# A change to a kernel

A Trainium2 kernel in Tile for eight cores. Each change is traced through the code before it is run; then its result is given, and at the end why.

## The reference

~~~python
import numpy as np
import jax
import jax.numpy as jnp
def _softmax(x, axis=-1):
    return jax.nn.softmax(x, axis=axis)
def _gelu(x):
    return jax.nn.gelu(x, approximate=True)
def _silu(x):
    return jax.nn.silu(x)
def _sigmoid(x):
    return jax.nn.sigmoid(x)
def _layernorm(x, axis=-1, eps=1e-05):
    m = jnp.mean(x, axis=axis, keepdims=True)
    v = jnp.var(x, axis=axis, keepdims=True)
    return (x - m) / jnp.sqrt(v + eps)
def _scatter_add(tgt, idx, src, axis=0):
    return tgt.at[idx].add(src)
def _segment_sum(src, seg, n):
    return jax.ops.segment_sum(src, seg, n)
kernel_name = 'mk_macaron_d1_jaxref_r8_82bf64'
def setup_float32(seed: int=0):
    np.random.seed(seed)
    _w = jnp.asarray
    def _L0_attn_setup():
        import jax, jax.numpy as jnp
        import numpy as np
        GAMMA = 0.96875
        H = 128
        B = 4
        L = 256
        key = jax.random.key(0)
        k0, k1, k2, k3, k4 = jax.random.split(key, 5)
        x = jax.random.normal(k0, (B, L, H), dtype=jnp.float32)
        weight_q = jax.random.normal(k1, (H, H), dtype=jnp.float32) / H
        weight_k = jax.random.normal(k2, (H, H), dtype=jnp.float32) / H
        weight_v = jax.random.normal(k3, (H, H), dtype=jnp.float32) / H
        theta = jax.random.normal(k4, (H,), dtype=jnp.float32) / H
        return {'x': x, 'weight_q': weight_q, 'weight_k': weight_k, 'weight_v': weight_v, 'theta': theta}
    _L0_attn_in = _L0_attn_setup()
    def _L0_ffn_setup():
        import jax, jax.numpy as jnp
        import numpy as np
        B, S, D, H, E, F, K = (2, 128, 128, 16, 8, 512, 2)
        EPS = 1e-05
        def _layernorm(x, g, b):
            mu = jnp.mean(x, axis=-1, keepdims=True)
            var = jnp.mean(jnp.square(x - mu), axis=-1, keepdims=True)
            return (x - mu) * jax.lax.rsqrt(var + EPS) * g + b
        key = jax.random.key(0)
        ks = jax.random.split(key, 12)
        w = lambda k, shape: jax.random.normal(k, shape, dtype=jnp.float32) * 0.02
        return {'x': jax.random.normal(ks[0], (B, S, D), dtype=jnp.float32), 'ln1_g': jnp.ones((D,), jnp.float32), 'ln1_b': jnp.zeros((D,), jnp.float32), 'ln2_g': jnp.ones((D,), jnp.float32), 'ln2_b': jnp.zeros((D,), jnp.float32), 'Wq': w(ks[1], (D, D)), 'Wk': w(ks[2], (D, D)), 'Wv': w(ks[3], (D, D)), 'Wo': w(ks[4], (D, D)), 'Wg': w(ks[5], (D, E)), 'W1': w(ks[6], (E, D, F)), 'b1': jnp.zeros((E, F), jnp.float32), 'W2': w(ks[7], (E, F, D)), 'b2': jnp.zeros((E, D), jnp.float32)}
    _L0_ffn_in = _L0_ffn_setup()
    _d = {'L0_attn_x': _L0_attn_in['x'], 'L0_attn_weight_q': _L0_attn_in['weight_q'], 'L0_attn_weight_k': _L0_attn_in['weight_k'], 'L0_attn_weight_v': _L0_attn_in['weight_v'], 'L0_attn_theta': _L0_attn_in['theta'], 'L0_ffn_ln1_g': _L0_ffn_in['ln1_g'], 'L0_ffn_ln1_b': _L0_ffn_in['ln1_b'], 'L0_ffn_ln2_g': _L0_ffn_in['ln2_g'], 'L0_ffn_ln2_b': _L0_ffn_in['ln2_b'], 'L0_ffn_Wq': _L0_ffn_in['Wq'], 'L0_ffn_Wk': _L0_ffn_in['Wk'], 'L0_ffn_Wv': _L0_ffn_in['Wv'], 'L0_ffn_Wo': _L0_ffn_in['Wo'], 'L0_ffn_Wg': _L0_ffn_in['Wg'], 'L0_ffn_W1': _L0_ffn_in['W1'], 'L0_ffn_b1': _L0_ffn_in['b1'], 'L0_ffn_W2': _L0_ffn_in['W2'], 'L0_ffn_b2': _L0_ffn_in['b2']}
    _x0 = _d['L0_attn_x']
    _d['L0_attn_x'] = jax.random.normal(jax.random.fold_in(jax.random.key(0), 1), (4, 1024, 128), dtype=_x0.dtype)
    del _x0
    return _d
def reference_float32(L0_attn_x, L0_attn_weight_q, L0_attn_weight_k, L0_attn_weight_v, L0_attn_theta, L0_ffn_ln1_g, L0_ffn_ln1_b, L0_ffn_ln2_g, L0_ffn_ln2_b, L0_ffn_Wq, L0_ffn_Wk, L0_ffn_Wv, L0_ffn_Wo, L0_ffn_Wg, L0_ffn_W1, L0_ffn_b1, L0_ffn_W2, L0_ffn_b2):
    def _L0_attn_ref(x, weight_q, weight_k, weight_v, theta):
        import jax, jax.numpy as jnp
        import numpy as np
        GAMMA = 0.96875
        H = 128
        B = 4
        L = 256
        Bb, Ll, Hh = x.shape
        dt = x.dtype
        seq = jnp.arange(1, Ll + 1, dtype=dt)
        zero = jnp.asarray(0.0, dtype=dt)
        thetas = jnp.exp(zero * seq[:, None] * theta[None, :])
        theta_conj = thetas
        q = jnp.matmul(x, weight_q) * thetas[None]
        k = jnp.matmul(x, weight_k) * theta_conj[None]
        v = jnp.matmul(x, weight_v)
        n = jnp.arange(Ll)
        diff = n[:, None] - n[None, :]
        D = jnp.where(diff >= 0, jnp.asarray(GAMMA, dt) ** diff.astype(dt), jnp.zeros((), dt))
        scores = jnp.einsum('bid,bjd->bij', q, k) * D[None]
        return jnp.einsum('bij,bjd->bid', scores, v)
    def _L0_ffn_ref(x, ln1_g, ln1_b, ln2_g, ln2_b, Wq, Wk, Wv, Wo, Wg, W1, b1, W2, b2):
        import jax, jax.numpy as jnp
        import numpy as np
        B, S, D, H, E, F, K = (2, 128, 128, 16, 8, 512, 2)
        EPS = 1e-05
        def _layernorm(x, g, b):
            mu = jnp.mean(x, axis=-1, keepdims=True)
            var = jnp.mean(jnp.square(x - mu), axis=-1, keepdims=True)
            return (x - mu) * jax.lax.rsqrt(var + EPS) * g + b
        Bb, Ss, Dd = x.shape
        Dh = Dd // H
        h = _layernorm(x, ln1_g, ln1_b)
        q = (h @ Wq).reshape(Bb, Ss, H, Dh)
        k = (h @ Wk).reshape(Bb, Ss, H, Dh)
        v = (h @ Wv).reshape(Bb, Ss, H, Dh)
        scores = jnp.einsum('bqhd,bkhd->bhqk', q, k) / jnp.sqrt(jnp.float32(Dh))
        attn = jax.nn.softmax(scores, axis=-1)
        ctx = jnp.einsum('bhqk,bkhd->bqhd', attn, v).reshape(Bb, Ss, Dd)
        x = x + ctx @ Wo
        m = _layernorm(x, ln2_g, ln2_b)
        xt = m.reshape(-1, Dd)
        T = xt.shape[0]
        probs = jax.nn.softmax(xt @ Wg, axis=-1)
        wts, idx = jax.lax.top_k(probs, K)
        wts = wts / jnp.sum(wts, axis=-1, keepdims=True)
        h1 = jax.nn.gelu(jnp.einsum('td,edf->etf', xt, W1) + b1[:, None, :])
        ye = jnp.einsum('etf,efd->etd', h1, W2) + b2[:, None, :]
        sel = ye[idx, jnp.arange(T)[:, None], :]
        moe_out = jnp.sum(wts[..., None] * sel, axis=1).reshape(Bb, Ss, Dd)
        return x + moe_out
    x = L0_attn_x
    x = x + 0.5 * _L0_ffn_ref(_layernorm(x, axis=-1), L0_ffn_ln1_g, L0_ffn_ln1_b, L0_ffn_ln2_g, L0_ffn_ln2_b, L0_ffn_Wq, L0_ffn_Wk, L0_ffn_Wv, L0_ffn_Wo, L0_ffn_Wg, L0_ffn_W1, L0_ffn_b1, L0_ffn_W2, L0_ffn_b2)
    x = x + _L0_attn_ref(_layernorm(x, axis=-1), L0_attn_weight_q, L0_attn_weight_k, L0_attn_weight_v, L0_attn_theta)
    x = x + 0.5 * _L0_ffn_ref(_layernorm(x, axis=-1), L0_ffn_ln1_g, L0_ffn_ln1_b, L0_ffn_ln2_g, L0_ffn_ln2_b, L0_ffn_Wq, L0_ffn_Wk, L0_ffn_Wv, L0_ffn_Wo, L0_ffn_Wg, L0_ffn_W1, L0_ffn_b1, L0_ffn_W2, L0_ffn_b2)
    return x
_drawn_inputs = setup_float32
def setup_float32(seed=0):
    import zlib
    import numpy as np
    out = dict(_drawn_inputs(seed))
    spreads = {'L0_ffn_ln1_g': (1.0, 0.6),
     'L0_ffn_ln1_b': (0.0, 0.8),
     'L0_ffn_ln2_g': (1.0, 0.6),
     'L0_ffn_ln2_b': (0.0, 0.737),
     'L0_ffn_b1': (0.0, 0.799),
     'L0_ffn_b2': (0.0, 0.444)}
    factors = {'L0_ffn_Wq': 8.0, 'L0_ffn_Wk': 8.0, 'L0_ffn_Wv': 8.0, 'L0_ffn_Wo': 8.0, 'L0_ffn_W1': 3.011}
    for name, (base, spread) in spreads.items():
        noise = np.random.default_rng([zlib.crc32(name.encode()), seed]).standard_normal(out[name].shape)
        drawn = base * np.exp(spread * noise) if base else spread * noise
        out[name] = jnp.asarray(drawn.astype(out[name].dtype))
    for name, factor in factors.items():
        out[name] = (out[name] * factor).astype(out[name].dtype)
    return out
def setup_inputs():
    return {k: jnp.asarray(v).astype(jnp.bfloat16) for k, v in setup_float32(0).items()}
def reference(**inputs):
    out = reference_float32(**{k: v.astype(jnp.float32) for k, v in inputs.items()})
    return jax.tree.map(lambda v: v.astype(jnp.bfloat16), out)
~~~

## The kernel

This version passes the check below. Parts that the changes do not touch are left out, as marked.

~~~python
# ... lines 1 to 6 stand in the diff
FR = mybir.dt.float32r
BF = mybir.dt.bfloat16
I32 = mybir.dt.int32
AF = mybir.ActivationFunctionType
ALU = mybir.AluOpType
AX = mybir.AxisListType
ET = mybir.EngineType
PSUM = bass.MemoryType.PSUM
EPS = 1e-5
GAMMA = 0.96875
SHIFT = 40.0
RL_LO, RL_HI = 1e-36, 1e30
NE = 8
def input_shard_spec():
    return {"L0_attn_x": (("core_a", "core_b"), None, None)}
def _consts():
# ... lines 23 to 29 stand in the diff
        dk.append(np.where(diff >= 0, GAMMA ** np.maximum(diff, 0).astype(np.float64), 0.0))
    grow = np.broadcast_to((GAMMA ** (i256 + 1.0))[None, :], (128, 256))
    aug = (p % 32 == 8).astype(np.float64)[:, None]
# ... lines 33 to 45 stand in the diff
    def later(self, delta, fn):
        self.seq += 1
        self.pend.append((self.step + delta, self.seq, fn))
    def chain(self, delta, fns, gap=2):
        def link(k):
            fns[k]()
            if k + 1 < len(fns):
                self.later(gap, lambda: link(k + 1))
        self.later(delta, lambda: link(0))
# ... lines 55 to 65 left out
    def run(self, items):
        n = len(items)
        def front(ix):
            ix = [items[i] for i in ix if i < n]
            for h in range(2):
                for it in ix:
                    it.front(h)
            for it in ix:
                it.act()
        front([0])
        front([1])
        self.due()
        front([2])
        if isinstance(items[0], self.serial):
            for i in range(n):
                front([i + 3])
                items[i].back(0)
                items[i].back(1)
                items[i].end()
                self.step += 1
                self.due()
            return
        for i in range(1, n + 1, 2):
            front([i + 2, i + 3])
            ix = [items[k] for k in (i - 1, i) if k < n]
            for h in range(2):
                for it in ix:
                    it.back(h)
            for it in ix:
                it.end()
            self.step += 2
            self.due()
# ... lines 98 to 107 stand in the diff
    mm = T.matmul
    with contextlib.ExitStack() as st:
# ... lines 110 to 119 stand in the diff
        xin = [cp.tile([128, 2, 128], BF, name=f"xin{c}") for c in range(4)]
# ... lines 121 to 149 stand in the diff
        wg = cp.tile([128, 8], BF, name="wg")
        nc.sync.dma_start(out=wg[:], in_=I["ffn_Wg"][:, :])
        b1 = cp.tile([1, NE, 512], BF, name="b1")
# ... lines 153 to 164 stand in the diff
            load_w(nc.sync, n)
        coef = cp.tile([128, 3], F32, name="coef")
        nc.sync.dma_start(out=coef[:], in_=coef_d[bass.ds(own, 1), :, :].rearrange("o p f -> p (o f)"))
# ... lines 168 to 180 stand in the diff
        wgp = cp.tile([128, 8], FR, name="wgp")
        pt_ = cp.tile([128, 128], BF, name="pmat")
        amat = cp.tile([128, 128], BF, name="amat")
        row127 = cp.tile([1, 128], BF, name="row127")
        V.memset(row127[:], 0.0)
        V.memset(row127[:, 127:128], 1.0)
        def stats(x, tag):
            bst = wk.tile([128, 2, 6], F32, tag="bst" + tag, name="bst")
            mv = wk.tile([128, 2, 2], F32, tag="mv" + tag, name="mv")
            for t in range(2):
                V.bn_stats(bst[:, t, :], x[:, t, :])
                V.bn_aggr(mv[:, t, :], bst[:, t, :])
            return mv
        def rstd(mv, tag, forms):
            n = 2 * len(forms)
            vv = wk.tile([128, n], F32, tag="vv" + tag, name="vv")
            r = wk.tile([128, n], F32, tag="r" + tag, name="r")
            for k, (a, b) in enumerate(forms):
                V.tensor_scalar(vv[:, 2 * k:2 * k + 2], mv[:, :, 1], a, b, ALU.mult, ALU.add)
            G.tensor_tensor(r[:], vv[:], mhalf.broadcast_to([128, n]), op=ALU.pow)
            return r
        ONE, TWO = (1.0, EPS), (1.0 + EPS, EPS * EPS)
        def normalize(dst, x, mv, r):
            for t in range(2):
                V.tensor_scalar(dst[:, t, :], x[:, t, :], mv[:, t, 0:1], r[:, t:t + 1], ALU.subtract, ALU.mult)
        def transp(n, fp):
            p = misc([128, 256], n.dtype, "pT")
            for t in range(2):
                T.transpose(p[:, 128 * t:128 * t + 128], n[:, t, :], idf if fp else idb[:])
            return p
        def exchange(src, dst, pat):
            with tc.collective(replica_groups=groups, shared_outs=[dst], sems=1) as cc:
                inc = cc.remote_dma_broadcast_einops(dst, src, remote_sem=cc.sems[0], repeat=pat)
                cc.wait_inc(cc.sems[0], inc, acquire=[dst])
        def proj_kq(g, c, hT):
            p = misc([128, 2, 256], name="pkq")
            mm(p[:, 0, :], wkp[:, g].rearrange("p h c -> p (h c)"), hT, start=True, stop=True)
            mm(p[:, 1, :], wqp[:, g].rearrange("p h c -> p (h c)"), hT, start=True, stop=True)
            V.tensor_scalar(KT[g][c][:], p[:, 0, :], kb, None, ALU.add)
            V.tensor_scalar(QT[g][c][:], p[:, 1, :], 8.0 ** -0.5, qb, ALU.mult, ALU.add)
        def proj_k(g, c, hT):
            p = misc([128, 256], name="pk")
            mm(p[:], wkp[:, g].rearrange("p h c -> p (h c)"), hT, start=True, stop=True)
            V.tensor_scalar(KT[g][c][:], p[:], kb, None, ALU.add)
        def proj_v(c, hT):
            p = misc([128, 2, 128], name="pv_")
            for t in range(2):
                mm(p[:, t, :], hT[:, 128 * t:128 * t + 128], wvr[:], start=(t == 0), stop=True, skip_group_check=True)
            V.tensor_copy(vaug[c][:, :, :, 0:8], p[:].rearrange("p t (h d) -> p t h d", d=8))
        pipe = Pipe()
        pipe.serial = ()
        class FFN:
            def __init__(self, f):
                self.f = f
                t = lambda n, shape, dt, **k: [wk.tile(shape, dt, tag=f"{n}{c}", name=f"{n}{f}{c}", **k) for c in range(2)]
                self.acc = t("acc", [128, 2, 128], F32)
# ... lines 237 to 243 stand in the diff
                self.__dict__.update(locals())
            def front(self, h):
                if h == 0:
                    self.sp = ps.tile([128, 2, 2, 256], F32, tag="S", bufs=3, name="sp")
                for j in range(2):
                    r = 32 * (2 * self.hp + j)
                    mm(self.sp[:, j, h, :], KT[self.g][self.ch][r:r + 9, 128 * h:128 * h + 128], QT[self.g][self.c][r:r + 9, :],
                       start=True, stop=True)
            def act(self):
                self.pt = wk.tile([128, 2, 2, 256], BF, tag="pt", bufs=5, name="pt")
                S.activation(self.pt[:], self.sp[:], AF.Exp)
            def back(self, h):
                F, g = self.F, self.g
                if self.first and h == 0 and self.hp == 0:
                    F.pv = ps.tile([128, 256], F32, tag="pv", name="pv")
                for j in range(2):
                    hd = 2 * self.hp + j
                    mm(F.pv[32 * hd:32 * hd + 32, :], vaug[self.ch][:, h, 4 * g + hd, :], self.pt[:, j, h, :],
                       start=(self.first and h == 0), stop=(self.last and h == 1), skip_group_check=True)
            def end(self):
                if not (self.last and self.hp == 1):
# ... lines 265 to 271 stand in the diff
                    V.tensor_tensor(u[:], F.pv[:], prev[:], op=ALU.add)
# ... lines 273 to 291 stand in the diff
                for g in range(4):
                    for k, ch in enumerate(chs):
                        for hp in range(2):
                            items.append(Att(F, c, g, ch, hp, k == 0, k == len(chs) - 1, fresh, final, safe))
            return items
        class Moe:
            def __init__(self, F, c, e):
                self.__dict__.update(locals())
            def front(self, h):
                if h == 0:
                    self.sp = ps.tile([128, 4, 256], F32, tag="S", bufs=3, name="hp")
                for q in (2 * h, 2 * h + 1):
                    mm(self.sp[:, q, :], w1p[:, self.e, 128 * q:128 * q + 128], self.F.mT[self.c][:], start=True, stop=True)
            def act(self):
                self.h1 = wk.tile([128, 4, 256], BF, tag="h1", bufs=4, name="h1")
                S.activation(self.h1[:], self.sp[:], AF.Gelu_apprx_tanh)
            def back(self, h):
                if h == 0:
                    self.y = ps.tile([128, 2, 128], F32, tag="pv", name="y")
                for q in (2 * h, 2 * h + 1):
                    for t in range(2):
                        mm(self.y[:, t, :], self.h1[:, q, 128 * t:128 * t + 128], w2[:, 4 * self.e + q, :],
                           start=(q == 0 and t == 0), stop=(q == 3), skip_group_check=True)
                if h == 1:
                    acc, w = self.F.acc[self.c], self.F.w[self.c]
                    for t in range(2):
                        V.scalar_tensor_tensor(acc[:, t, :], self.y[:, t, :], w[:, t, self.e:self.e + 1], acc[:, t, :], op0=ALU.mult, op1=ALU.add)
            def end(self):
                pass
        pipe.serial = Moe
        def post(F, c):
            s = {}
            def p1():
                wo = misc([128, 2, 128], name="wo")
                for g in range(4):
                    for t in range(2):
                        mm(wo[:, t, :], F.cx[c][:, g, 128 * t:128 * t + 128], wop[:, g, :],
                           start=(g == 0 and t == 0), stop=(g == 3), skip_group_check=True)
                x2 = s["x2"] = wk.tile([128, 2, 128], F32, tag="x2", name="x2")
# ... lines 331 to 341 stand in the diff
                lp = misc([128, 2, 8], name="lp")
                for t in range(2):
                    mm(lp[:, t, :], F.mT[c][:, 128 * t:128 * t + 128], wgp[:], start=(t == 0), stop=True, skip_group_check=True)
                lg = wk.tile([128, 2, 8], F32, tag="lg", name="lg")
                V.tensor_copy(lg[:], lp[:])
                top = wk.tile([128, 2, 8], F32, tag="top", name="top")
                for t in range(2):
                    V.max(top[:, t, :], lg[:, t, :])
                sm = wk.tile([128, 2], F32, tag="sm", name="sm")
                V.tensor_tensor(sm[:], top[:, :, 0], top[:, :, 1], op=ALU.add)
                z = wk.tile([128, 2, 8], F32, tag="z", name="z")
                msk = wk.tile([128, 2, 8], F32, tag="msk", name="msk")
                for t in range(2):
                    V.tensor_scalar(z[:, t, :], lg[:, t, :], 2.0, sm[:, t:t + 1], ALU.mult, ALU.subtract)
                    V.tensor_scalar(msk[:, t, :], lg[:, t, :], top[:, t, 1:2], 0.25, ALU.is_ge, ALU.mult)
                S.activation(z[:], z[:], AF.Tanh, scale=0.5)
                V.scalar_tensor_tensor(F.w[c][:], z[:], 1.0, msk[:], op0=ALU.add, op1=ALU.mult)
            def p4():
                p = misc([8, 256], name="pw")
                for t in range(2):
                    T.transpose(p[:, 128 * t:128 * t + 128], F.w[c][:, t, :], idf)
                wT = s["wT"] = wk.tile([8, 256], BF, tag="wT", name="wT")
                V.tensor_copy(wT[:], p[:])
            def p5():
                p = misc([128, 2, 128], name="pb")
                for t in range(2):
                    mm(p[:, t, :], s["wT"][:, 128 * t:128 * t + 128], b2[:], start=(t == 0), stop=True, skip_group_check=True)
# ... lines 369 to 383 stand in the diff
                for c in range(2):
                    for g in range(4):
                        for t in range(2):
                            mt = wk.tile([128, 128], F32, tag="mt", name="mt")
                            V.memset(mt[:], 0.0)
                            for hd in range(4):
                                r = 32 * hd
                                sp = ps.tile([128, 2, 2, 256], F32, tag="S", bufs=3, name="spx")
                                for ch in range(4):
                                    mm(sp[:, ch // 2, ch % 2, :], QT[g][c][r:r + 8, 128 * t:128 * t + 128], KT[g][ch][r:r + 8, :],
                                       start=True, stop=True)
                                mx = wk.tile([128, 1], F32, tag="mx", name="mx")
                                V.tensor_reduce(mx[:], sp[:].rearrange("p a b q -> p (a b q)"), axis=AX.X, op=ALU.max)
                                V.tensor_scalar(mt[:, r + 8:r + 9], mx[:], -1.0, SHIFT, ALU.mult, ALU.add)
                            p = misc([128, 128], name="pmt")
                            T.transpose(p[:], mt[:], idf)
                            V.tensor_tensor(QT[g][c][:, 128 * t:128 * t + 128], QT[g][c][:, 128 * t:128 * t + 128], p[:], op=ALU.add)
# ... lines 401 to 444 stand in the diff
            V.tensor_scalar(pt_[:], idb[:], g2, s[:, 0:1], ALU.mult, ALU.add)
            V.tensor_copy(pt_[:, 127:128], bb2)
            p = misc([128, 8], name="pg")
            mm(p[:], pt_[:], wg[:], start=True, stop=True)
            V.tensor_copy(wgp[:], p[:])
        def w_prep(e):
            p = misc([128, 512], name="pw1")
            mm(p[:], pt_[:], w1[:, e, :], start=True, stop=False)
            mm(p[:], row127[:], b1[:, e, :], start=False, stop=True)
            V.tensor_copy(w1p[:, e, :], p[:])
        aT = {}
        def a_prep(n):
            p = misc([128, 128], BF, "pa")
            T.transpose(p[:], wn[n][:], idb[:])
            aT[n] = cp.tile([128, 128], BF, name="t_" + n)
            V.tensor_copy(aT[n][:], p[:])
        def a_prep2():
            p = misc([128, 128], name="pa2")
            mm(p[:], aT["attn_weight_q"][:], aT["attn_weight_k"][:], start=True, stop=True)
            V.tensor_copy(amat[:], p[:])
# ... lines 465 to 471 stand in the diff
        fallback(F0)
        pidv = V.partition_id()
        pa, pb = pidv // 2, 1 - pidv % 2
        def partner(all_):
            return all_[:].rearrange("p (a b) f -> p a b f", b=2)[:, bass.ds(pa, 1), bass.ds(pb, 1), :].rearrange("p a b f -> p (a b f)")
        F1 = FFN(1)
        F1.x = [None, None]
        F1.x1 = [cp.tile([128, 2, 128], F32, name=f"x1b_{c}") for c in range(2)]
        R = [{}, {}]
        def retention(c):
            s = R[c]
            acc = F0.acc[c]
            def r1():
                mv = stats(acc, "r")
                r = rstd(mv, "r", [ONE])
                s["n"] = wk.tile([128, 2, 128], BF, tag="rn", name="rn")
                normalize(s["n"], acc, mv, r)
            def r2():
                p = transp(s["n"], False)
                s["nT"] = wk.tile([128, 256], BF, tag="nT", name="nT")
                V.tensor_copy(s["nT"][:], p[:])
            def r3():
                p = misc([128, 2, 128], name="vps")
                for t in range(2):
                    mm(p[:, t, :], s["nT"][:, 128 * t:128 * t + 128], wn["attn_weight_v"][:], start=(t == 0), stop=True, skip_group_check=True)
                vd = s["vd"] = wk.tile([128, 2, 128], BF, tag="vd", name="vd")
# ... lines 498 to 501 left out
            def r4():
# ... lines 503 to 509 left out
            def r5():
# ... lines 511 to 516 left out
            def r6():
                p = misc([128, 2, 256], name="sps")
                for t in range(2):
                    mm(p[:, t, :], s["nT"][:, 128 * t:128 * t + 128], s["qT"][:], start=True, stop=True)
                s["sd"] = wk.tile([128, 512], BF, tag="sd", name="sd")
                V.tensor_tensor(s["sd"][:], p[:].rearrange("p t q -> p (t q)"), DK, op=ALU.mult)
            def r7():
                s["nr"] = cp.tile([128, 128], BF, name=f"nr{c}")
                V.tensor_copy(s["nr"][:], partner(s["nall"]))
                ss = s["ss"] = wk.tile([128, 128], BF, tag="ss", name="ss")
                if c == 0:
                    V.tensor_scalar(ss[:], s["nr"][:], coef[:, 0:1], None, ALU.mult)
                else:
                    a = wk.tile([128, 128], F32, tag="ssa", name="ssa")
                    V.tensor_scalar(a[:], R[0]["nst"][:], GAMMA ** 256, None, ALU.mult)
                    V.scalar_tensor_tensor(a[:], R[0]["nr"][:], coef[:, 1:2], a[:], op0=ALU.mult, op1=ALU.add)
                    V.scalar_tensor_tensor(ss[:], s["nr"][:], coef[:, 2:3], a[:], op0=ALU.mult, op1=ALU.add)
                p = misc([128, 2, 128], name="rps")
                for tq in range(2):
                    for tk in range(2):
                        mm(p[:, tq, :], s["sd"][:, 256 * tk + 128 * tq:256 * tk + 128 * tq + 128], s["vt"][:, tk, :],
                           start=(tq == 0 and tk == 0), stop=False, skip_group_check=True)
                for tq in range(2):
                    mm(p[:, tq, :], s["qd"][:, 128 * tq:128 * tq + 128], ss[:], start=False, stop=True, skip_group_check=True)
                xB = s["xB"] = cp.tile([128, 2, 128], F32, name=f"xB{c}")
                V.tensor_tensor(xB[:], acc[:], p[:], op=ALU.add)
                F1.x[c] = xB[:]
                mv = stats(xB, "h")
# ... lines 545 to 557 stand in the diff
            for d, f in zip(steps, fns):
# ... lines 559 to 579 stand in the diff
        pipe.run([Moe(F1, 0, e) for e in range(NE)])
        pipe.flush()
        fallback(F1)
        ov = outs[0].rearrange("b (c h p t) d -> c h p b (t d)", c=2, h=2, t=2)
        def output(c):
            yo = cp.tile([128, 256], BF, name=f"yo{c}")
            V.tensor_copy(yo[:], F1.acc[c][:].rearrange("p t d -> p (t d)"))
            yall = cp.tile([128, 8, 256], BF, name=f"yall{c}")
            exchange(yo[:], yall[:], "R p f -> S p R f")
# ... lines 589 to 591 left out
        pipe.run([Moe(F1, 1, e) for e in range(NE)])
        pipe.flush()
        output(1)
~~~

## The check

Each version is built for the chip and then run in the instruction-level simulator with its race detector on. The run must end, and the outputs must be finite and agree with the reference within bounds. A version can fail by a data race, a semaphore race, a deadlock, NaN or inf, wrong values, a read of memory that it has not written, or a refusal by the build. The simulator fills memory that was never written with NaN and refuses most reads of bytes that still belong to an earlier tile. Tile gives a tile its slot at its first write; tiles of one tag take their slots in the order in which the code first writes them, while other ready work may be reordered; a deadlock over slots is found when the kernel is built.

## Change 1, to the kernel above

~~~diff
--- before.py
+++ after.py
@@ -1,6 +1,5 @@
 import contextlib
 import numpy as np
-import ml_dtypes
 import concourse.bass as bass
 from concourse import mybir
 F32 = mybir.dt.float32
@@ -23,7 +22,7 @@
     p = np.arange(128)
     i256 = np.concatenate([2 * p, 2 * p + 1])
     ident = np.eye(128)
-    esel = (p[:, None] == (32 * (p[None, :] // 32) + 8)).astype(np.float64)
+    esel = (p[:, None] == (32 * np.arange(4)[None, :] + 8)).astype(np.float64)
     dk = []
     for tk in range(2):
         diff = i256[None, :] - (2 * p + tk)[:, None]
@@ -33,13 +32,13 @@
     e127 = (p == 127).astype(np.float64)[:, None]
     one = np.ones((128, 1))
     cols = [-SHIFT * aug, aug, e127, 1 - e127, -e127, -0.5 * one, one, 0 * one,
-            GAMMA ** (255.0 - 2 * p)[:, None], GAMMA ** (254.0 - 2 * p)[:, None]]
-    c0 = np.concatenate([ident] + cols, axis=1)
-    c1 = np.concatenate([esel] + dk + [grow], axis=1)
+            GAMMA ** (255.0 - 2 * p)[:, None], GAMMA ** (254.0 - 2 * p)[:, None], EPS * EPS * one]
+    c0 = np.concatenate([ident] + cols + [esel], axis=1)
+    c1 = np.concatenate(dk + [grow], axis=1)
     coef = np.zeros((2, 128, 3))
     coef[0, :] = [0.0, 1.0, 0.0]
     coef[1, :] = [1.0, GAMMA ** 512.0, 1.0]
-    return c0.astype(np.float32), c1.astype(np.float32), ident.astype(ml_dtypes.bfloat16), coef.astype(np.float32)
+    return c0.astype(np.float32), c1.astype(np.float32), coef.astype(np.float32)
 class Pipe:
     def __init__(self):
         self.step, self.seq, self.pend = 0, 0, []
@@ -98,10 +97,9 @@
 def kernel(tc, ins, outs):
     nc = tc.nc
     V, S, G, T = nc.vector, nc.scalar, nc.gpsimd, nc.tensor
-    c0_np, c1_np, idb_np, coef_np = _consts()
+    c0_np, c1_np, coef_np = _consts()
     c0_d = nc.inline_tensor(c0_np, name="c0d")
     c1_d = nc.inline_tensor(c1_np, name="c1d")
-    idb_d = nc.inline_tensor(idb_np, name="idbd")
     coef_d = nc.inline_tensor(coef_np, name="coefd")
     groups = [list(range(8))]
     I = {k[3:]: v for k, v in ins.items()}
@@ -110,10 +108,17 @@
         cp = st.enter_context(tc.tile_pool(name="cp", bufs=1))
         wk = st.enter_context(tc.tile_pool(name="wk", bufs=2))
         ps = st.enter_context(tc.tile_pool(name="ps", bufs=1, space=PSUM))
-        st.enter_context(tc.manual_schedule(engines={ET.PE, ET.Activation}))
+        st.enter_context(tc.manual_schedule(engines={ET.PE, ET.Activation, ET.DVE}))
         def misc(shape, dtype=F32, name="mi"):
             return ps.tile(shape, dtype, tag="misc", name=name)
-        S.preload_act_table_set("exp_and_others")
+        wn = {}
+        def load_w(e, n):
+            wn[n] = cp.tile([128, 128], BF, name="w_" + n)
+            e.dma_start(out=wn[n][:], in_=I[n][:, :])
+        c0 = cp.tile([128, 143], F32, name="c0")
+        nc.scalar.dma_start(out=c0[:], in_=c0_d[:])
+        load_w(nc.scalar, "ffn_Wk")
+        load_w(nc.scalar, "ffn_Wq")
         pid = nc.sync.partition_id()
         own = pid % 2
         oth = 1 - own
@@ -121,29 +126,26 @@
         for c in range(4):
             o = (own, oth)[c // 2]
             nc.sync.dma_start(out=xin[c][:], in_=I["attn_x"][0, bass.ds(o * 256 + 512 * (c % 2), 256), :].rearrange("(p t) d -> p t d", t=2))
-        wn = {}
-        def load_w(e, n):
-            wn[n] = cp.tile([128, 128], BF, name="w_" + n)
-            e.dma_start(out=wn[n][:], in_=I[n][:, :])
-        c0 = cp.tile([128, 138], F32, name="c0")
-        nc.scalar.dma_start(out=c0[:], in_=c0_d[:])
+        load_w(nc.scalar, "ffn_Wv")
+        S.preload_act_table_set("natural_log_exp_and_others")
         vecs = cp.tile([4, 128], BF, name="vecs")
         for i, n in enumerate(("ffn_ln1_g", "ffn_ln1_b", "ffn_ln2_g", "ffn_ln2_b")):
             G.dma_start(out=vecs[i:i + 1, :], in_=I[n][None, :])
-        idb = cp.tile([128, 128], BF, name="idb")
-        nc.scalar.dma_start(out=idb[:], in_=idb_d[:])
-        load_w(nc.scalar, "ffn_Wq")
-        load_w(nc.scalar, "ffn_Wk")
-        load_w(nc.scalar, "ffn_Wv")
-        c1 = cp.tile([128, 896], F32, name="c1")
-        nc.sync.dma_start(out=c1[:], in_=c1_d[:])
         idf = c0[:, 0:128]
         qb, kb, e127, m127, ne127, mhalf, onec, zero = (c0[:, 128 + i:129 + i] for i in range(8))
         gv = [c0[:, 136 + t:137 + t] for t in range(2)]
-        DK = c1[:, 128:640]
-        grow = c1[:, 640:896]
+        eps2c = c0[:, 138:139]
+        w1 = cp.tile([128, NE, 512], BF, name="w1")
+        w2 = cp.tile([128, NE * 4, 128], BF, name="w2")
+        w1v = I["ffn_W1"].rearrange("e d f -> d e f")
+        w2v = I["ffn_W2"].rearrange("e (c f) d -> f (e c) d", f=128)
+        for e in range(0, NE, 2):
+            nc.sync.dma_start(out=w1[:, e:e + 2, :], in_=w1v[:, e:e + 2, :])
+        c1 = cp.tile([128, 768], F32, name="c1")
+        nc.sync.dma_start(out=c1[:], in_=c1_d[:])
+        DK = c1[:, 0:512]
+        grow = c1[:, 512:768]
         wop = cp.tile([128, 4, 128], BF, name="wop")
-        G.memset(wop[:], 0.0)
         wov = I["ffn_Wo"].rearrange("(g hh d) n -> hh d g n", g=4, hh=4)
         for hh in range(4):
             nc.sync.dma_start(out=wop[32 * hh:32 * hh + 8, :, :], in_=wov[hh])
@@ -153,12 +155,6 @@
         nc.sync.dma_start(out=b1[:], in_=I["ffn_b1"][None, :, :])
         b2 = cp.tile([8, 128], BF, name="b2")
         nc.sync.dma_start(out=b2[:], in_=I["ffn_b2"][:, :])
-        w1 = cp.tile([128, NE, 512], BF, name="w1")
-        w2 = cp.tile([128, NE * 4, 128], BF, name="w2")
-        w1v = I["ffn_W1"].rearrange("e d f -> d e f")
-        w2v = I["ffn_W2"].rearrange("e (c f) d -> f (e c) d", f=128)
-        for e in range(0, NE, 2):
-            nc.sync.dma_start(out=w1[:, e:e + 2, :], in_=w1v[:, e:e + 2, :])
         for e in range(0, NE, 2):
             nc.sync.dma_start(out=w2[:, 4 * e:4 * e + 8, :], in_=w2v[:, 4 * e:4 * e + 8, :])
         for n in ("attn_weight_q", "attn_weight_k", "attn_weight_v"):
@@ -168,13 +164,18 @@
         wqp = cp.tile([128, 4, 4, 32], FR, name="wqp")
         wkp = cp.tile([128, 4, 4, 32], FR, name="wkp")
         wvr = cp.tile([128, 128], FR, name="wvr")
-        esel = cp.tile([128, 128], FR, name="esel")
+        esel = cp.tile([128, 4], FR, name="esel")
+        idr = cp.tile([128, 128], FR, name="idr")
+        idb = cp.tile([128, 128], BF, name="idb")
+        zb = cp.tile([128, 1], BF, name="zb")
+        V.memset(zb[:], 0.0)
         vecT = cp.tile([128, 4], F32, name="vecT")
         g1, bb1, g2, bb2 = (vecT[:, i:i + 1] for i in range(4))
         vaug = [cp.tile([128, 2, 16, 32], BF, name=f"vaug{c}") for c in range(4)]
         for c in range(4):
             G.memset(vaug[c][:], 0.0)
             G.memset(vaug[c][:, :, :, 8:9], 1.0)
+        G.memset(wop[:], 0.0)
         KT = [[cp.tile([128, 256], FR, name=f"KT{g}{c}") for c in range(4)] for g in range(4)]
         QT = [[cp.tile([128, 256], FR, name=f"QT{g}{c}") for c in range(2)] for g in range(4)]
         w1p = cp.tile([128, NE, 512], FR, name="w1p")
@@ -237,7 +238,7 @@
                 self.mT = t("mT", [128, 256], FR, bufs=1)
                 self.w = t("w", [128, 2, 8], F32)
                 self.cx = t("cx", [128, 4, 256], BF, bufs=1)
-                self.rr = wk.tile([128, 16], F32, tag="rr", name=f"rr{f}")
+                self.rr = wk.tile([128, 8, 8], F32, tag="rr", name=f"rr{f}")
                 self.u = {}
         class Att:
             def __init__(self, F, c, g, ch, hp, first, last, fresh, final, safe):
@@ -265,7 +266,7 @@
                     return
                 F, g, c, key = self.F, self.g, self.c, (self.c, self.g)
                 prev = F.u.get(key)
-                u = wk.tile([128, 256], FR if self.final else F32, tag="u" if self.final else f"up{g}", name="u")
+                u = wk.tile([128, 256], FR if self.final else F32, tag="u" if self.final else f"up{g}", bufs=3 if self.final else 2, name="u")
                 if self.fresh:
                     V.tensor_copy(u[:], F.pv[:])
                 else:
@@ -273,19 +274,25 @@
                 F.u[key] = u
                 if not self.final:
                     return
-                def norm():
-                    lb = misc([128, 256], name="lb")
-                    mm(lb[:], esel[:], u[:], start=True, stop=True)
-                    rl = wk.tile([128, 256], F32, tag="rl", name="rl")
-                    V.reciprocal(rl[:], lb[:])
-                    V.tensor_tensor(F.cx[c][:, g, :], u[:], rl[:], op=ALU.mult)
-                    if not self.safe:
-                        k = 4 * c + g
-                        V.tensor_reduce(F.rr[:, k:k + 1], rl[:], axis=AX.X, op=ALU.max)
-                        V.tensor_reduce(F.rr[:, 8 + k:9 + k], rl[:], axis=AX.X, op=ALU.min)
-                pipe.later(2, norm)
+                n = {}
+                def norm1():
+                    lp = misc([128, 2, 4], name="lT")
+                    for t in range(2):
+                        mm(lp[:, t, :], u[:, 128 * t:128 * t + 128], esel[:], start=(t == 0), stop=True, skip_group_check=True)
+                    rT = n["rT"] = wk.tile([128, 2, 4, 32], FR, tag="rT", name="rT")
+                    k = 4 * c + g
+                    rr = F.rr[:, k, :] if not self.safe else wk.tile([128, 8], F32, tag="rrs", name="rrs")[:]
+                    V.reciprocal(rr, lp[:].rearrange("p t h -> p (t h)"))
+                    V.tensor_copy(rT[:].rearrange("p t h d -> p (t h) d"), rr.unsqueeze(2).broadcast_to([128, 8, 32]))
+                def norm2():
+                    rl = misc([128, 2, 128], name="rl")
+                    for t in range(2):
+                        mm(rl[:, t, :], n["rT"][:, t].rearrange("p h d -> p (h d)"), idr[:], start=(t == 0), stop=True, skip_group_check=True)
+                    V.tensor_tensor(F.cx[c][:, g, :], u[:], rl[:].rearrange("p t q -> p (t q)"), op=ALU.mult)
+                pipe.later(2, norm1)
+                pipe.later(4, norm2)
                 if g == 3:
-                    pipe.chain(4, post(F, c))
+                    pipe.chain(6, post(F, c))
         def att_items(F, passes, safe=False):
             items = []
             for c, chs, fresh, final in passes:
@@ -331,11 +338,12 @@
                 V.tensor_tensor(x2[:], F.x1[c][:], wo[:], op=ALU.add)
                 mv = stats(x2, "p")
                 r = rstd(mv, "p", [ONE])
-                n = s["n"] = wk.tile([128, 2, 128], F32, tag="np", name="np")
-                normalize(n, x2, mv, r)
+                s["n"] = wk.tile([128, 2, 128], F32, tag="np", name="np")
+                s["ln"] = (s["n"], x2, mv, r)
                 V.scalar_tensor_tensor(F.acc[c][:].rearrange("p t d -> p (t d)"), x2[:].rearrange("p t d -> p (t d)"), 0.5,
                                        F.x[c].rearrange("p t d -> p (t d)"), op0=ALU.mult, op1=ALU.add)
             def p2():
+                normalize(*s["ln"])
                 p = transp(s["n"], True)
                 V.tensor_scalar(F.mT[c][:], p[:], m127, e127, ALU.mult, ALU.add)
             def p3():
@@ -369,15 +377,16 @@
                 V.tensor_tensor(F.acc[c][:], F.acc[c][:], p[:], op=ALU.add)
             return [p1, p2, p3, p4, p5]
         def check_flag(F):
-            ok = wk.tile([128, 16], F32, tag="ok", name="ok")
-            V.tensor_scalar(ok[:, 0:8], F.rr[:, 0:8], RL_HI, None, ALU.is_le)
-            V.tensor_scalar(ok[:, 8:16], F.rr[:, 8:16], RL_LO, None, ALU.is_ge)
-            p = misc([1, 16], name="okp")
+            ok = wk.tile([128, 128], F32, tag="ok", name="ok")
+            rr = F.rr[:].rearrange("p a b -> p (a b)")
+            V.tensor_scalar(ok[:, 0:64], rr, RL_HI, None, ALU.is_le)
+            V.tensor_scalar(ok[:, 64:128], rr, RL_LO, None, ALU.is_ge)
+            p = misc([1, 128], name="okp")
             mm(p[:], onec, ok[:], start=True, stop=True)
             tot = wk.tile([1, 1], F32, tag="tot", name="tot")
             V.tensor_reduce(tot[:], p[:], axis=AX.X, op=ALU.add)
             F.fl = wk.tile([1, 1], I32, tag="fl", name="fl")
-            V.tensor_scalar(F.fl[:], tot[:], 2047.5, None, ALU.is_lt)
+            V.tensor_scalar(F.fl[:], tot[:], 16383.5, None, ALU.is_lt)
         def fallback(F):
             rv = nc.values_load(F.fl[0:1, 0:1], min_val=0, max_val=1)
             with tc.If(rv > 0):
@@ -401,44 +410,58 @@
                 pipe.run(att_items(F, [(c, (0, 1, 2, 3), True, True) for c in range(2)], safe=True))
                 pipe.flush()
                 pipe.run([Moe(F, 0, e) for e in range(NE)])
-        vp = misc([128, 4], BF, "vp")
-        T.transpose(vp[:], vecs[:], idb[0:4, 0:4])
-        V.tensor_copy(vecT[:], vp[:])
-        for dst, n in ((wkp, "ffn_Wk"), (wqp, "ffn_Wq")):
-            V.tensor_copy(dst[:].rearrange("p g h d -> p (g h d)"), zero.broadcast_to([128, 512]))
-            V.tensor_copy(dst[:, :, :, 0:8], wn[n][:].rearrange("p (g h d) -> p g h d", g=4, h=4))
-        V.tensor_copy(wvr[:], wn["ffn_Wv"][:])
         hT = [cp.tile([128, 256], FR, name=f"hT{c}") for c in range(4)]
         F0 = FFN(0)
         F0.x = [xin[c][:] for c in range(2)]
         F0.x1 = [cp.tile([128, 2, 128], F32, name=f"x1_{c}") for c in range(2)]
-        sx = {}
-        def ln_in(c):
-            mv = stats(xin[c], f"i{c}")
-            r = rstd(mv, f"i{c}", [TWO] + ([ONE] if c < 2 else []))
-            n = sx[c] = wk.tile([128, 2, 128], F32, tag=f"nin{c}", bufs=1, name=f"n{c}")
-            normalize(n, xin[c], mv, r)
-            if c < 2:
-                normalize(F0.x1[c], xin[c], mv, r[:, 2:4])
-        def tr_in(c):
-            p = transp(sx[c], True)
-            V.tensor_scalar(hT[c][:], p[:], g1, bb1, ALU.mult, ALU.add)
-        for c in range(4):
-            ln_in(c)
-        tr_in(0)
-        proj_kq(0, 0, hT[0][:])
-        V.tensor_copy(esel[:], c1[:, 0:128])
+        nin = [cp.tile([128, 2, 128], F32, name=f"nin{c}") for c in range(4)]
+        mvs = [None] * 4
         def lam(f, *a):
             return lambda: f(*a)
-        for d, f in ((0, lam(proj_kq, 1, 0, hT[0][:])), (0, lam(proj_v, 0, hT[0][:])), (0, lam(proj_kq, 2, 0, hT[0][:])),
-                     (2, lam(proj_kq, 3, 0, hT[0][:])), (2, lam(tr_in, 1)), (4, lam(proj_kq, 0, 1, hT[1][:])),
-                     (4, lam(tr_in, 2)), (6, lam(proj_v, 1, hT[1][:])), (6, lam(proj_k, 0, 2, hT[2][:])),
-                     (6, lam(tr_in, 3)), (8, lam(proj_k, 0, 3, hT[3][:])), (8, lam(proj_v, 2, hT[2][:])),
-                     (10, lam(proj_v, 3, hT[3][:]))):
+        def tr_in(c):
+            p = transp(nin[c], True)
+            V.tensor_scalar(hT[c][:], p[:], g1, bb1, ALU.mult, ALU.add)
+        for dst in (wkp, wqp):
+            V.tensor_copy(dst[:].rearrange("p g h d -> p (g h d)"), zb[:].broadcast_to([128, 512]))
+        mvs[0] = stats(xin[0], "i0")
+        ra = cp.tile([128, 2], F32, name="ra")
+        S.activation(ra[:], mvs[0][:, :, 1], AF.Ln, bias=eps2c, scale=1.0 + EPS)
+        S.activation(ra[:], ra[:], AF.Exp, scale=-0.5)
+        S.preload_act_table_set("exp_and_others")
+        for dst, n in ((wkp, "ffn_Wk"), (wqp, "ffn_Wq")):
+            V.tensor_copy(dst[:, :, :, 0:8], wn[n][:].rearrange("p (g h d) -> p g h d", g=4, h=4))
+        V.tensor_copy(idb[:], idf)
+        vp = misc([128, 4], BF, "vp")
+        T.transpose(vp[:], vecs[:], idb[0:4, 0:4])
+        normalize(nin[0], xin[0], mvs[0], ra)
+        V.tensor_copy(vecT[:], vp[:])
+        tr_in(0)
+        V.tensor_copy(wvr[:], wn["ffn_Wv"][:])
+        mvs[1] = stats(xin[1], "i1")
+        rb = [None] * 4
+        rb[1] = rstd(mvs[1], "i1", [TWO])
+        proj_kq(0, 0, hT[0][:])
+        def ln23():
+            for c in (2, 3):
+                mvs[c] = stats(xin[c], f"i{c}")
+                rb[c] = rstd(mvs[c], f"i{c}", [TWO])
+        def norm_in(c):
+            normalize(nin[c], xin[c], mvs[c], rb[c])
+        def x1_a():
+            rb[0] = [rstd(mvs[c], f"x{c}", [ONE]) for c in range(2)]
+            V.tensor_copy(esel[:], c0[:, 139:143])
+            V.tensor_copy(idr[:], idf)
+        def x1_b(c):
+            normalize(F0.x1[c], xin[c], mvs[c], rb[0][c])
+        for d, f in ((0, lam(proj_kq, 1, 0, hT[0][:])), (0, lam(proj_v, 0, hT[0][:])), (0, lam(proj_kq, 2, 0, hT[0][:])), (0, lam(norm_in, 1)),
+                     (2, lam(tr_in, 1)), (2, lam(proj_kq, 3, 0, hT[0][:])), (4, ln23),
+                     (6, lam(proj_v, 1, hT[1][:])), (6, lam(norm_in, 2)), (8, lam(tr_in, 2)), (10, lam(norm_in, 3)), (12, lam(proj_v, 2, hT[2][:])),
+                     (12, x1_a), (14, lam(tr_in, 3)), (20, lam(proj_v, 3, hT[3][:])), (18, lam(x1_b, 0)), (20, lam(x1_b, 1))):
             pipe.later(d, f)
-        for g in (1, 2, 3):
-            for k, f in enumerate((lam(proj_kq, g, 1, hT[1][:]), lam(proj_k, g, 2, hT[2][:]), lam(proj_k, g, 3, hT[3][:]))):
-                pipe.later(4 + 6 * g + 2 * k, f)
+        for g in range(4):
+            pipe.later((4, 4, 6, 8)[g], lam(proj_kq, g, 1, hT[1][:]))
+            pipe.later(10 + 2 * g, lam(proj_k, g, 2, hT[2][:]))
+            pipe.later(18 + 2 * g, lam(proj_k, g, 3, hT[3][:]))
         def w_prep0():
             s = wk.tile([128, 1], F32, tag="ng", name="ng")
             V.tensor_tensor(s[:], g2, ne127, op=ALU.mult)
@@ -465,7 +488,8 @@
         prep = [w_prep0] + [lam(w_prep, e) for e in range(NE)] + [lam(a_prep, "attn_weight_q"), lam(a_prep, "attn_weight_k"), a_prep2]
         for k, f in enumerate(prep):
             pipe.later(38 + 2 * k, f)
-        pipe.run(att_items(F0, [(0, (0,), True, False), (0, (1, 2, 3), False, True), (1, (0, 1, 2, 3), True, True)]))
+        pipe.run(att_items(F0, [(0, (0,), True, False), (0, (1,), False, False), (0, (2,), False, False), (0, (3,), False, True),
+                                (1, (0, 1, 2, 3), True, True)]))
         pipe.later(8, lam(check_flag, F0))
         pipe.run([Moe(F0, 0, e) for e in range(NE)])
         pipe.flush()
@@ -545,13 +569,13 @@
                 r = rstd(mv, "h", [TWO, ONE])
                 s["n2"] = wk.tile([128, 2, 128], F32, tag="n2", name="n2")
                 normalize(s["n2"], xB, mv, r)
-                normalize(F1.x1[c], xB, mv, r[:, 2:4])
+                s["x1"] = (F1.x1[c], xB, mv, r[:, 2:4])
             def r8():
                 p = transp(s["n2"], True)
                 V.tensor_scalar(hT[c][:], p[:], g1, bb1, ALU.mult, ALU.add)
                 s["hall"] = cp.tile([128, 8, 256], FR, name=f"hall{c}")
                 exchange(hT[c][:], s["hall"][:], "R p f -> S p R f")
-            return [r1, r2, r3, r4, r5, r6, r7, r8]
+            return [r1, r2, r3, r4, r5, r6, r7, r8, lambda: normalize(*s["x1"])]
         def partner_h(c):
             V.tensor_copy(hT[2 + c][:], partner(R[c]["hall"]))
         def at(steps, fns):
@@ -559,21 +583,21 @@
                 pipe.later(d, f)
         ret = retention(0)
         ret[0]()
-        at((0, 1, 2, 3, 4, 6, 8), ret[1:])
+        at((0, 1, 2, 3, 4, 6, 8, 8), ret[1:])
         pipe.run([Moe(F0, 1, e) for e in range(NE)])
         pipe.flush()
         ret = retention(1)
         ret[0]()
         proj_kq(0, 0, hT[0][:])
         for d, f in ((0, lam(proj_kq, 1, 0, hT[0][:])), (0, lam(proj_v, 0, hT[0][:])), (0, lam(proj_kq, 2, 0, hT[0][:])),
-                     (2, lam(proj_kq, 3, 0, hT[0][:])), (4, lam(partner_h, 0)), (8, lam(proj_v, 2, hT[2][:])),
-                     (12, lam(proj_v, 1, hT[1][:])), (18, lam(partner_h, 1)), (20, lam(proj_v, 3, hT[3][:]))):
+                     (2, lam(proj_kq, 3, 0, hT[0][:])), (2, lam(partner_h, 0)), (6, lam(proj_v, 2, hT[2][:])),
+                     (14, lam(proj_v, 1, hT[1][:])), (16, lam(partner_h, 1)), (22, lam(proj_v, 3, hT[3][:]))):
             pipe.later(d, f)
-        at((0, 2, 4, 4, 6, 8, 10), ret[1:])
+        at((0, 2, 4, 4, 6, 8, 10, 20), ret[1:])
         for g in range(4):
             pipe.later(4 + 2 * g, lam(proj_k, g, 2, hT[2][:]))
             pipe.later(12 + 2 * g, lam(proj_kq, g, 1, hT[1][:]))
-            pipe.later(20 + 2 * g, lam(proj_k, g, 3, hT[3][:]))
+            pipe.later(18 + 2 * g, lam(proj_k, g, 3, hT[3][:]))
         pipe.run(att_items(F1, [(0, (0,), True, False), (0, (2,), False, False), (0, (1,), False, False), (0, (3,), False, True),
                                 (1, (0, 1, 2, 3), True, True)]))
         pipe.later(8, lam(check_flag, F1))
~~~

### Trace

1. Hunks, in diff order.
- Imports and `_consts`: `esel` becomes [128,4]; `c0` becomes ident + 11 columns + esel; `c1` loses esel; the bf16 identity input goes.
- Schedule: `ET.DVE` joins `manual_schedule`.
- Loads: `c0` is 143 wide, `c1` 768; the `w1` loads move up; the act set becomes natural_log_exp; `G.memset(wop[:], 0.0)` leaves its place before the `wov` DMAs.
- Tiles: `esel` [128,4] FR, `idr`, `idb`, `zb`; `G.memset(wop[:], 0.0)` reappears after the `vaug` memsets.
- FFN/Att: `rr` is [128,8,8]; tag `u` has 3 slots and `up{g}` 2; `norm` splits into `norm1` and `norm2` on tag misc.
- `post`: normalize moves to p2. `check_flag` counts 128 columns.
- Prologue: Ln/Exp rstd for chunk 0, new step table, `x1_a`, `x1_b`, one chunk per pass for c=0.
- Retention: the x1 normalize is deferred; steps of `partner_h`, `proj_k` and `proj_v` change.

2. Constants. Columns: 128 ident, then -SHIFT·aug, aug, e127, 1-e127, -e127, -0.5, one, zero, two gammas, EPS²: 11, so esel starts at 139. `eps2c = c0[:, 138:139]` and `c0[:, 139:143]` agree, 143 in total. `c1` is 2·256 + 256 = 768, with DK at 0:512 and grow at 512:768. Correct.

3. Does DVE in code order make a cycle over the one misc bank? PSUM holds S at 3×2 banks, pv 1, misc 1: 8. In the prologue `T.transpose(vp...)` is followed by `normalize(nin[0]...)` and `V.tensor_copy(vecT[:], vp[:])`, then `tr_in(0)` writes the next misc tile. The release precedes the next first write in code order. `norm1` finishes with lT at `V.reciprocal`, two steps before `norm2` writes rl. PE, ACT and DVE all follow that order, and the waits on GpSimd's pow point backwards only. No cycle.

4. `wop`. The writers, as the code now stands:
`wop = cp.tile([128, 4, 128], BF, name="wop")`
`nc.sync.dma_start(out=wop[32 * hh:32 * hh + 8, :, :], in_=wov[hh])` for hh = 0..3, filling partitions 0–7, 32–39, 64–71, 96–103;
then, after wg, b1, b2, w2, the attention weights, coef and the vaug memsets, `G.memset(wop[:], 0.0)`.
Question: can the memset still come first? Accesses are ordered by code order: the memset overlaps all four DMA writes, so it is a write after write and waits for them. It covers all 128 partitions and all 4·128 columns. No printed line loads `wop` again; the left-out lines lie in Pipe, in retention's r3–r5 and in `output`. So `wop` is all zero when p1 reads it.

5. Following it: p1 runs `mm(wo[:, t, :], F.cx[c][:, g, ...], wop[:, g, :], ...)`; the product is 0 for every token. `V.tensor_tensor(x2[:], F.x1[c][:], wo[:], op=ALU.add)` gives x2 = x1, and `ctx @ Wo` vanishes from both FFN blocks. Size: Wv and Wo are scaled by 8, sd 0.16, so v and q, k are about 0.16·√128 ≈ 1.8 per element for a unit row; scores have sd near 3, so the softmax is peaked and ctx is of order 1. `ctx @ Wo` is then of order 1 against x1 of order 1. It shifts x2, layer norm 2, the routing and the output by 0.5 times it directly. That is far above bf16 rounding. All values stay finite: zero is written memory and the layer norm sees x1.

6. Does anything fail before that? New norm: `mm(lp[:, t, :], u[...128 columns], esel[:], start=(t == 0)...)` gives lp[q, t, h] = u[32h+8, q], the denominator. t=1 has no start, but t=0 cleared the bits of that bank over all quadrants (the Trainium skill, PSUM page), so it overwrites. `rT` repeats each reciprocal 32 times; the matmul against `idr` transposes it to rl[(h d), q]. One PSUM input in `V.tensor_tensor(F.cx...)`: legal. `esel` and `idr` are written by `x1_a` at 12, while the first final `end` is item 25, near step 24. Written first.

7. Step table, F0. Fronts 2k+1, 2k+2 run at step 2k-2. Item 8 (chunk 1, g0) is fronted at i=5, step 4, after the due of step 4 has run `proj_kq(0,1)`; its `tr_in(1)` ran at 2. Item 10 is at step 6 (proj 4), item 14 at step 10 (proj 8). Item 16 is at step 12 (proj_k 10, tr_in 8, norm_in 6, ln23 4). Item 24 is at step 20 (proj_k 18, tr_in 14). `vaug[1]` is written at 6 and read by backs at step 8; `vaug[2]` at 12 for 16; `vaug[3]` at 20 for 24. `x1_b` at 18 and 20 precedes p1 past step 30. Every producer is coded first.

8. F1: partner_h(0) at 2, proj_k chunk 2 from 4, proj_v(2) at 6 for backs at 8; r8 of c=1 at 10, proj_kq chunk 1 from 12, proj_v(1) at 14 for 16; partner_h(1) at 16, proj_k chunk 3 from 18, front at 20; proj_v(3) at 22 for 24. DVE waits for remote data only after its own core's exchange is coded, so no cross-core cycle appears. `s["x1"]` is set in r7, and the lambda follows at 8 and at 20.

9. `check_flag`: 64+64 columns, 128 partitions, 16384 ones; threshold 16383.5. All eight `F.rr[:, k, :]` are written for k = 4c+g. `up{g}` with 2 slots: the third tile takes the first's slot, whose last reader was the second's add. Tag `u` with 3 slots is read until norm2, four steps on, while a new u arrives every two steps; its reader is coded before the fourth write. No fault.

10. Ln/Exp: ln((1+EPS)·var + EPS²), then exp(-0.5·), matches form TWO; the preloaded set holds both functions by the Trainium skill's ScalarE page. `zb` is memset before its broadcast copy, and `idb` is copied from idf before the vp transpose.

11. Weighing: the schedule, slots and operands close. One fault is left and it is certain on every schedule: the zeroing of `wop` now follows its loads, so the output projection is erased. No race, since the two writes are ordered; no NaN. The forecast is finite outputs that miss the reference.

Verdict before the run: it gives wrong values (chance of passing: 3 in 100).

### Result

The version gave wrong values.

~~~text
AssertionError: relative error 9.439326e-01 > 2e-2
assert 0.9439325778716022 < 0.02
~~~

## Trying a fix

Steps 4 and 5 found this fault: the late `G.memset(wop[:], 0.0)` erases the four `wov` loads, so `ctx @ Wo` is missing from both FFN blocks. That explains the relative error 9.439326e-01 against 2e-2. The zeroing has to precede the loads in code order.

~~~diff
--- before.py
+++ after.py
@@ -147,4 +147,5 @@
         grow = c1[:, 512:768]
         wop = cp.tile([128, 4, 128], BF, name="wop")
+        G.memset(wop[:], 0.0)
         wov = I["ffn_Wo"].rearrange("(g hh d) n -> hh d g n", g=4, hh=4)
         for hh in range(4):
@@ -176,5 +177,4 @@
             G.memset(vaug[c][:], 0.0)
             G.memset(vaug[c][:, :, :, 8:9], 1.0)
-        G.memset(wop[:], 0.0)
         KT = [[cp.tile([128, 256], FR, name=f"KT{g}{c}") for c in range(4)] for g in range(4)]
         QT = [[cp.tile([128, 256], FR, name=f"QT{g}{c}") for c in range(2)] for g in range(4)]
~~~

The memset again comes before the four `wov` DMAs, which overwrite rows 0-7, 32-39, 64-71 and 96-103, while the other rows stay zero. Each DMA waits for the memset, which waits for nothing, so no cycle arises, and no space is added. The remaining risk is a wrong value in `norm1`, `norm2` or the Ln/Exp form that the large error hid; a recount of their indices and steps finds none. Chance of passing: 93 in 100.

The patched version passed the check.

The pass bears out the cause. The patch cures the fault: the weights again land over the zeros. It gives up one line of the change, the memset's later place behind the `vaug` memsets, and keeps the rest. "which waits for nothing" holds for data: `wop` has no earlier access, though the `vecs` DMAs stand before it on GpSimd. The printed code shows no other place to mend. The patched version was not run on a chip.

## Why change 1 failed

The rule that decides is that Tile orders overlapping writes as the code writes them, so the last one coded is what stays. It comes from Tile's tracking of writes after writes, not from the message. Before the change the memset was coded ahead of the loads, and that order protected the weights. A chip would be harmed too: the program itself orders the zeroing last, so the same wrong numbers would come out there (not run).

The trace in hindsight. The forecast before the run of change 1 was right. Steps 4 and 5 decided it, and both hold: the first found the order of the writes, the second carried the zeros to the output.

The pass of the patched version, which keeps the changed schedule, slots and `norm1`/`norm2`, settles in the simulator the doubts of steps 3 and 6 to 10. Step 5's size estimate was a rough guess; the message confirms only that the error is large. Steps 7 and 8 count steps through `Pipe` lines that are partly left out.

To carry over. When a change moves a whole-tile memset, check that it still stands in the code before every partial load whose data must survive in that tile, since ordered writes raise no race and simply leave the last one.
